# A change to a kernel

A Trainium2 kernel in raw Bass. Each change is traced through the code before it is run; then its result is given, and at the end why.

## The inputs

From the reference program:

~~~python
kernel_name = 'mk_adaln_ffn_d4_seqx_r8_fb1cd3'
~~~

The reference program's inputs, by name, type and shape:

~~~text
x: float32 [4, 256, 256]
fside_BxSxS_0: float32 [4, 256, 256]
cond_512: float32 [4, 64]
L0_cond_w: float32 [256]
L0_cond_u: float32 [256]
L0_ffn_w_gate: float32 [1024, 256]
L0_ffn_w_up: float32 [1024, 256]
L0_ffn_w_down: float32 [256, 1024]
L1_cond_w: float32 [256]
L1_cond_u: float32 [256]
L1_ffn_rw1: float32 [256, 128]
L1_ffn_rw2: float32 [128, 8]
L1_ffn_w1: float32 [8, 256, 1024]
L1_ffn_b1: float32 [8, 1024]
L1_ffn_w2: float32 [8, 1024, 256]
L1_ffn_b2: float32 [8, 256]
L2_cond_w: float32 [256]
L2_cond_u: float32 [256]
L2_ffn_wq_gate: int32 [704, 256]
L2_ffn_s_gate: float32 [704]
L2_ffn_wq_up: int32 [704, 256]
L2_ffn_s_up: float32 [704]
L2_ffn_wq_down: int32 [256, 704]
L2_ffn_s_down: float32 [256]
L3_cond_w: float32 [256]
L3_cond_u: float32 [256]
L3_ffn_ln_w: float32 [256]
L3_ffn_ln_b: float32 [256]
L3_ffn_W1: float32 [1024, 256]
L3_ffn_b1: float32 [1024]
L3_ffn_W2: float32 [256, 1024]
L3_ffn_b2: float32 [256]
~~~

## The kernel

This version passes the check below. Parts that the changes do not touch are left out, as marked.

~~~python
from contextlib import ExitStack
import concourse.bass as bass
from concourse import mybir
P = 128
ALU = mybir.AluOpType
ACT = mybir.ActivationFunctionType
F32 = mybir.dt.float32
F32R = mybir.dt.float32r
BF16 = mybir.dt.bfloat16
I32 = mybir.dt.int32
I16 = mybir.dt.int16
U32 = mybir.dt.uint32
AX = mybir.AxisListType
MAGIC = 1.5 * 2.0 ** 23
def bass_adaln_ffn_stack(nc: bass.Bass, A, out: bass.AP):
    B, S, C = A["x_bsc"].shape[0], 256, 256
    NT = B * S
    T = NT // P
# ... lines 19 to 22 left out
    E = A["moe_w1"].shape[0]
# ... lines 24 to 30 left out
    RING = 3
    TILES = 2 * NT // P + E - 1
    with ExitStack() as ctx:
# ... lines 34 to 84 left out
        EW = W2_AT + IC * C
# ... lines 86 to 103 left out
        res = big[:, 4864:5888].bitcast(BF16).rearrange("p (t c) -> p t c", t=T)
# ... lines 105 to 113 left out
        ob = big[:, 12800:13312].bitcast(BF16).rearrange("p (t c) -> p t c", t=4)
        b1t = big[:, 13312:13824].bitcast(BF16)
        w3nat = [ek[:].rearrange("p k t -> p (k t)"), ekv[:].rearrange("p k t -> p (k t)")]
        w3q = v[:].rearrange("p k t -> p (k t)").bitcast(BF16).rearrange("p (m n) -> p m n", m=2)
# ... lines 118 to 165 left out
        rowi = sb("rowi", [P, TILES], U32)
        rowo = sb("rowo", [P, TILES], U32)
        row_c = sb("row_c", [P, 3, TILES])
        of_tile = sb("of_tile", [P, TILES + 1])
        last_e = sb("last_e", [P, 3, E])
        last_w2 = sb("last_w2", [P, C])
        last_g = sb("last_g", [P, IC])
        nti = small[:, 72:80]
        tend = small[:, 80:88]
        tbase = small[:, 88:96]
        iota_t = sb("iota_t", [P, TILES])
        tcmp_all = sb("tcmp", [P, 24, E])
        tcmp = tcmp_all[:, 0:TILES]
        ex3 = small[:, 864:1120].rearrange("p (k n) -> p k n", k=4)
        ex_w = [ex3, tcmp_all[:].rearrange("p t e -> p (t e)").rearrange("p (k n) -> p k n", k=3)]
        te_ = sb("te_", [P, 3, TILES])
        table = sb("table", [P, 2 * TILES + E], I32)
        crow_i = sb("crow_i", [P, 1], U32)
        sgu = small[:, 848:860].rearrange("p (m c) -> p m c", m=2)
        st3 = small[:, 1120:1168].rearrange("p (t s) -> p t s", t=T)
        mv3 = small[:, 1168:1184].rearrange("p (t s) -> p t s", t=T)
        pexp = small[:, 1184:1192]
        hrT = db
        NAMES = """zeroed ld_sgu ld_v ld_small ld_w ld_w3 ld_cb y1_ready y1_tr cum_ready
            table_ready rowo_ready xt_ready xt_copy h1_ready ld_b2
            yo_ready ld_v1 ld_wgu ld_wd ld_x ld_router ld_l2 ld_l3rows consts iota_done
            act_step dve_step pool_step tf_sum tf_ready tf2_ready decay_ready sx_ready ek_raw ek_ready ekv_ready clamped euk_ready
            ratio_ready gv0_ready swept den_ps num_ps dc_ready n3_taken r0_ready num_used wabs wabs_sum wscale_ready w_ternary y0_ready
            stat_sq stat_max stat_tok pow_ready scale_ready q_magic q_tr qT_ready gu_ready
            silu_ready z_ready sq2 amax2 rms2_in rms2_pow scale2 q2_magic q2_tr q2T_ready
            down_ready x_l0 sig1 yT_ready rh_ready rh_gelu logits lg_shift lg_exp last_gelu last_sum last_ps last_row  masks_ready             gate_ready gcT_tr gcT_ready ps1_ready ps2_ready bias_ready l1_done             w3q w3t w3_copy l2_int xt2_tr sig2 y2_ready y2h_ready y2T_ready gu2_ready silu2_ready h2_ready down2 x_l2             r3_tr r3_copy sig3 y3_ready var3 pow3 hq3 hq3_tr hq3T u3_ready a3_ready g3_ready q3_ready
            q3_tr q3T_ready d3_ready ob_ready x_done stored w3_copy2 r3_copy2 bias_added br_ready b1_ready ld_b1 b1_turned b1s_ready w1_ready y1_stored a_ready b_ready rows_ps rows_ready ek_free zero_row""".split()
        s = {n: sem(n) for n in NAMES}
        ld_xg = [sem(f"ld_xg_{i}") for i in range(3)]
        yg_stored = [sem(f"yg_stored_{i}") for i in range(2)]
        ld_yr = [sem(f"ld_yr_{p}") for p in range(G)]
        block = ctx.enter_context(nc.Block())
        HP2 = HC2 // 2
        turns = ["x0"]
        for p in range(G):
            turns += [(p, c, m) for c in range(HP2) for m in range(2)]
            if p == 0:
                turns += [f"x{q}" for q in range(1, G)]
        bias_banks = (3, 4, 5, 7)
        last_bank = (ps[6], ps[3])
        def bank_of(turn):
            return ps[turns.index(turn) % 3]
        def freed(turn):
            n = turns.index(turn) - 3
            if n < 0:
                return None
            last = turns[n]
            if isinstance(last, str):
                return "sig2", int(last[1]) + 1
            return ("h2_ready" if last[2] else "silu2_ready"), HP2 * last[0] + last[1] + 1
        def tile_cols(i):
            return slice(i * P, (i + 1) * P)
        def down_bank(i):
            return ps[4][:, 0:C] if i == T - 1 else ps[2][:, (i % 2) * C:(i % 2 + 1) * C]
        def add_down(dve, ve, i):
            dve.wait_ge(s["down_ready"], i + 1 if i >= T - 2 else 2 * (i // 2) + 2)
            ve.scalar_tensor_tensor(x[:, i], down_bank(i), fx[:, 1, i:i + 1], x[:, i],
                                    ALU.mult, ALU.add).then_inc(s["x_l0"], 1)
        def transpose_w3(pe, te):
            pe.wait_ge(s["w3q"], 2)
            for b in range(4):
                bank = ps[b][:].bitcast(BF16)
                for j in range(8):
                    if b < 2:
                        src = w3q[:, 0, j * C + b * P:j * C + (b + 1) * P]
                    else:
                        c, k = 4 * (b - 2) + j // 2, j % 2
                        src = w3q[:, 1, k * H3:(k + 1) * H3].rearrange("p (i r) -> p r i", r=HC3)[:, c]
                    ins = te.transpose(bank[:, j * P:(j + 1) * P], src, identb[:])
                ins.then_inc(s["w3t"], 1)
        @block.sync
        def _(sp):
            sp.dma_start(cond[:], A["cond"].unsqueeze(0).to_broadcast([P, B, A["cond"].shape[1]])).then_inc(s["ld_small"], 16)
            sp.dma_start(wu[:], A["wu_cols"]).then_inc(s["ld_small"], 16)
            kT = A["kT"].rearrange("(k p) t -> p k t", p=P)
            sp.dma_start(v[:, 0], kT[:, 0]).then_inc(s["ld_v"], 16)
            sp.dma_start(v[:, 1], kT[:, 1]).then_inc(s["ld_v1"], 16)
            for m, n in enumerate(("gateT", "upT")):
                sp.dma_start(wgu[:, m], A[n].rearrange("(k p) h -> p k h", p=P)).then_inc(s["ld_wgu"], 16)
            sp.dma_start(wd, A["downT"].rearrange("(c p) n -> p c n", p=P)).then_inc(s["ld_wd"], 16)
            sp.dma_start(x[:], A["x_bsc"].rearrange("b (s p) c -> p (b s) c", p=P)).then_inc(s["ld_x"], 16)
            sp.dma_start(rw1[:], A["rw1"].rearrange("(k p) n -> p k n", p=P)).then_inc(s["ld_router"], 16)
            sp.dma_start(rw2[:], A["rw2"]).then_inc(s["ld_router"], 16)
            sp.dma_start(cb[E:2 * E, :], A["moe_b2"]).then_inc(s["ld_b2"], 16)
            sp.dma_start(sgu, A["s_gu"]).then_inc(s["ld_sgu"], 16)
            sp.wait_ge(s["zeroed"], 1)
            sp.dma_start(Y1[0:1, :], zeros[0:1, :]).then_inc(s["zero_row"], 16)
            sp.wait_ge(s["x_l0"], T)
            sp.dma_start(b1r, A["moe_b1"]).then_inc(s["ld_b1"], 16)
            for e in range(E):
                if e == RING:
                    sp.wait_ge(s["table_ready"], 1)
                if e >= RING:
                    last = sp.value_load(table[0:1, 2 * TILES + e - RING:2 * TILES + e - RING + 1], min_val=1, max_val=TILES)
                    sp.wait_ge(s["ps2_ready"], last)
                at = (e % RING) * EW
                sp.dma_start(big[:, at:at + W2_AT].rearrange("p (k i) -> p k i", k=KC),
                             A["moe_w1"][e].rearrange("(k p) i -> p k i", p=P)).then_inc(s["ld_w"], 16)
                sp.dma_start(big[:, at + W2_AT:at + EW].rearrange("p (c n) -> p c n", c=IC),
                             A["moe_w2"][e].rearrange("(c p) n -> p c n", p=P)).then_inc(s["ld_w"], 16)
                sp.wait_ge(s["ld_w"], 32 * (e + 1))
            sp.wait_ge(s["last_row"], 1)
            sp.dma_start(cb[E - 1:E, :], last_w2[E - 1:E, :]).then_inc(s["ld_cb"], 16)
            for b in range(2):
                sp.wait_ge(yg_stored[b], 16 * ((TILES + 1 - b) // 2))
            sp.dma_start(cb[0:E - 1, :], YT[1 + 2 * NT:2 * NT + E, :]).then_inc(s["ld_cb"], 16)
            sp.wait_ge(s["ratio_ready"], 4)
            sp.wait_ge(s["ps1_ready"], 2 * TILES)
            for p in range(G):
                for k in range(2):
                    at = 1 + k * NT + 2 * p * P
                    sp.dma_start(yr[k][:, 2 * p:2 * p + 2], YT[at:at + 2 * P, :].rearrange("(t p) c -> p t c", p=P)).then_inc(ld_yr[p], 16)
            out_v = out.rearrange("b (s p) c -> p (b s) c", p=P)
            for i in range(T):
                sp.wait_ge(s["x_done"], i + 1)
                sp.dma_start(out_v[:, i], x[:, i]).then_inc(s["stored"], 16)
            sp.wait_ge(s["stored"], 16 * T)
        @block.gpsimd
        def _(pool):
            gp = nc.gpsimd
            steps = [0]
            def link(ins):
                steps[0] += 1
                ins.then_inc(s["pool_step"], 1)
                pool.wait_ge(s["pool_step"], steps[0])
            gp.memset(zeros[:], 0.0).then_inc(s["zeroed"], 1)
            gp.memset(tri[:], 1.0)
            gp.memset(reset, 1.0)
            gp.memset(fresh, 1.0)
            gp.memset(identf[:], 0.0)
            gp.memset(nident, 0.0)
            gp.memset(onesf[:], 1.0)
            gp.memset(magic[:, 0:1], MAGIC)
            gp.memset(magic[:, 1:2], -MAGIC)
            gp.memset(pexp, -0.5)
            for w in (decay0[0], decay0[1], template):
                gp.memset(w[:, 0:NT + 1:S], 0.0)
            link(gp.iota(cand[:, 0, :].bitcast(I32), pattern=[[1, E]], base=0, channel_multiplier=0))
            gp.tensor_copy(iota_e, cand[:, 0, :].bitcast(I32))
            link(gp.iota(crow_i[:].bitcast(I32), pattern=[[0, 1]], base=0, channel_multiplier=1))
            gp.tensor_copy(iota_p[:, 0:1], crow_i[:].bitcast(I32))
            link(gp.iota(rowi[:, 0:1].bitcast(I32), pattern=[[0, 1]], base=1, channel_multiplier=1))
            gp.tensor_copy(iota_p[:, 1:2], rowi[:, 0:1].bitcast(I32))
            link(gp.iota(xg[:, 0, 0:P].bitcast(I32), pattern=[[1, P]], base=0, channel_multiplier=0))
            gp.tensor_copy(iota_r[:], xg[:, 0, 0:P].bitcast(I32))
            link(gp.iota(xg[:, 1, 0:2 * T].bitcast(I32), pattern=[[1, 2 * T]], base=0, channel_multiplier=0))
            gp.tensor_copy(iota_i[:], xg[:, 1, 0:2 * T].bitcast(I32).rearrange("p (k t) -> p k t", k=2))
            link(gp.iota(table[:, 0:TILES], pattern=[[1, TILES]], base=0, channel_multiplier=0))
            gp.tensor_copy(iota_t[:], table[:, 0:TILES])
            gp.affine_select(out=tri[:], in_=tri[:], compare_op=ALU.is_gt, fill=0.0, base=0,
                             pattern=[[1, P]], channel_multiplier=-1)
            gp.memset(reset.rearrange("p (e t) -> p e t", t=T)[:, :, 0:1], 0.0)
            gp.memset(fresh.rearrange("p (t e) -> p t e", e=E)[:, :, 0:1], 0.0).then_inc(s["iota_done"], 1)
            link(gp.affine_select(out=identf[:], in_=identf[:], compare_op=ALU.not_equal, fill=1.0, base=0,
                                  pattern=[[-1, P]], channel_multiplier=1))
            gp.affine_select(out=nident, in_=nident, compare_op=ALU.not_equal, fill=-1.0, base=0,
                             pattern=[[-1, P]], channel_multiplier=1)
            gp.tensor_copy(identb[:], identf[:]).then_inc(s["consts"], 1)
            def power(i, src_sem, n, dst, src, dst_sem):
                pool.wait_ge(src_sem, n)
                gp.tensor_tensor(dst, src, pexp[:, 0:dst.shape[1]], ALU.pow).then_inc(dst_sem, 1)
# ... lines 332 to 334 left out
            for b in range(T // 2):
                pool.wait_ge(s["y1_ready"], b + 1)
                gp.dma_start(Y1[1 + 2 * b * P:1 + (2 * b + 2) * P, :].rearrange("(t p) c -> p t c", p=P),
# ... lines 338 to 341 left out
            def bias_term(n):
                if n == 0:
                    link(gp.memset(pick[:], 0.0))
                    for row in (0, 64, 96):
                        link(gp.memset(pick[row:row + 1, :], 1.0))
                    pool.wait_ge(s["ld_l3rows"], 16 * 5)
                    link(gp.tensor_copy(br, brf))
                elif n == 4:
                    gp.tensor_copy(br[96:P], brf[96:P]).then_inc(s["br_ready"], 1)
                    pool.wait_ge(s["br_ready"], 1)
                elif n == 2:
                    link(gp.tensor_copy(br[64:P], brf[64:P]))
                else:
                    part = slice(64, P) if n == 1 else slice(96, P)
                    link(gp.tensor_tensor(brf[part], brf[part], br[part], ALU.subtract))
            for j in range(TILES + 5):
                if j < TILES:
                    if j >= 3:
                        pool.wait_ge(s["xt_ready"], j - 2)
                    gp.indirect_dma_start(out=xg[:, j % 3], out_offset=None, in_=Y1,
                                          in_offset=bass.IndirectOffsetOnAxis(ap=rowi[:, j:j + 1], axis=0)).then_inc(ld_xg[j % 3], 16)
                if j == 5:
                    pool.wait_ge(s["rowo_ready"], 1)
                if j >= 6:
                    pool.wait_ge(yg_stored[(j - 6) % 2], 16 * ((j - 6) // 2 + 1))
                if j >= TILES:
                    if j == TILES:
                        for b in range(3):
                            pool.wait_ge(ld_xg[b], 16 * ((TILES + 2 - b) // 3))
                        bias_term(0)
                    if j < TILES + 4:
                        bias_term(j - TILES + 1)
                if j >= 5:
                    pool.wait_ge(s["yo_ready"], j - 4)
                    gp.indirect_dma_start(out=YT, out_offset=bass.IndirectOffsetOnAxis(ap=rowo[:, j - 5:j - 4], axis=0),
# ... lines 377 to 382 stand in the diff
            steps = [0]
            def link(ins):
                steps[0] += 1
                ins.then_inc(s["act_step"], 1)
                act.wait_ge(s["act_step"], steps[0])
            act.wait_ge(s["ld_small"], 32)
            link(sc.activation(ew[:], wu[:, 0], ACT.Exp))
            link(sc.activation(ew[:], ew[:], ACT.Exp, scale=-1.0))
            act.wait_ge(s["tf_sum"], 1)
            sc.activation(tf[:, 1], tf[:, 0], ACT.Exp).then_inc(s["tf_ready"], 1)
            def exp_k(k):
                act.wait_ge(s["ek_raw"], k + 1)
                sc.activation(ek[:, k], ek[:, k], ACT.Exp).then_inc(s["ek_ready"], 1)
            def euk(n):
                act.wait_ge(s["clamped"], n + 1)
                sc.activation(g[:, (n // KC) % 2, n % KC], g[:, (n // KC) % 2, n % KC], ACT.Exp).then_inc(s["euk_ready"], 1)
            def decay_of(n):
                if n >= 2:
                    act.wait_ge(s["swept"], 4 if n == 2 else 12)
                sc.activation(decay0[n], template, ACT.Copy, scale=ew[:, n // KC, n % KC:n % KC + 1]).then_inc(s["decay_ready"], 1)
            def invert(n):
                if n < 3:
                    act.wait_ge(s["dc_ready"], n + 1)
                else:
                    act.wait_ge(s["n3_taken"], 2)
                link(sc.activation(r0[n], dc[n % 2], ACT.Ln))
                sc.activation(r0[n], r0[n], ACT.Exp, scale=-1.0).then_inc(s["r0_ready"], 1)
# ... lines 410 to 478 left out
            def evict(i):
                for h in range(2):
                    act.wait_ge(s["q2_tr"], 2 * i + h + 1)
                    if i >= 2:
                        act.wait_ge(s["down_ready"], i - 1)
# ... lines 484 to 507 left out
            for i in range(T):
                act.wait_ge(s["x_l0"], i + 1)
                sc.activation(y1[:, i], x[:, i], ACT.Sigmoid).then_inc(s["sig1"], 1)
            for h in range(2):
                for k in range(KC):
                    act.wait_ge(s["y1_tr"], 2 * h + k + 1)
                    sc.activation(yT[:, k, h * 512:(h + 1) * 512], ps[4 + 2 * h + k][:], ACT.Copy).then_inc(s["yT_ready"], 1)
            for h in range(2):
                act.wait_ge(s["rh_ready"], h + 1)
                sc.activation(hrT[:, h * 512:(h + 1) * 512], ps[h][:], ACT.Gelu).then_inc(s["rh_gelu"], 1)
            act.wait_ge(s["lg_shift"], 1)
            sc.activation(pr, lg, ACT.Exp).then_inc(s["lg_exp"], 1)
            for n in range(4, 2 * L):
                euk(n)
            def copy_gcT(h):
                act.wait_ge(s["gcT_tr"], h + 1)
                sc.activation(gcT[:, h * 512:(h + 1) * 512], ps[6][0:2 * E, :], ACT.Copy).then_inc(s["gcT_ready"], 1)
            def copy_w1(j):
                at = act.value_load(table[0:1, j:j + 1], min_val=0, max_val=(RING - 1) * EW)
                landed = act.value_load(table[0:1, TILES + j:TILES + j + 1], min_val=32, max_val=32 * E)
                act.wait_ge(s["ld_w"], landed)
                if j >= 3:
                    act.wait_ge(s["ps1_ready"], 2 * (j - 3) + 2)
                elif j == 2:
                    act.wait_ge(s["y1_stored"], 16 * (T // 2))
                sc.activation(w1c[j % 3], big[:, bass.ds(at, W2_AT)], ACT.Copy).then_inc(s["w1_ready"], 1)
# ... lines 534 to 537 left out
            def copy_xT(j):
                act.wait_ge(s["xt_ready"], j + 1)
                if j >= 2:
                    act.wait_ge(s["ps1_ready"], 2 * (j - 1))
                sc.activation(ygT[:, j % 2].rearrange("p k t -> p (k t)"), ps[0][:, 0:C], ACT.Copy).then_inc(s["xt_copy"], 1)
            def gelu_tile(j):
                if j >= 2:
                    act.wait_ge(s["ps2_ready"], j - 1)
                for c in range(IC):
                    if c % 4 == 0:
                        act.wait_ge(s["ps1_ready"], 2 * j + c // 4 + 1)
# ... lines 549 to 552 left out
            def store_yo(j):
                act.wait_ge(s["ps2_ready"], j + 1)
# ... lines 555 to 561 left out
            sc.activation(last_g[:], b1s[:, :, TILES], ACT.Gelu).then_inc(s["last_gelu"], 1)
# ... lines 563 to 594 left out
            act.wait_ge(s["last_ps"], 1)
            sc.activation(last_w2[0:E, :], ps[6][0:E, 0:C], ACT.Copy).then_inc(s["last_row"], 1)
            store_yo(TILES - 1)
            for b in range(2, 4):
                act.wait_ge(s["w3t"], b + 1)
                sc.activation(w3T[:, 1, (b - 2) * 1024:(b - 1) * 1024], ps[b][:].bitcast(BF16), ACT.Copy).then_inc(s["w3_copy2"], 1)
            for b in range(2, 4):
                act.wait_ge(s["r3_tr"], b + 1)
                sc.activation(r3t[:, 2 * b:2 * b + 2].rearrange("p t c -> p (t c)"), ps[4 + b][:], ACT.Copy).then_inc(s["r3_copy2"], 1)
            def sigmoid_l2(p):
                act.wait_ge(s["xt2_tr"], p + 1)
                sc.activation(yT[:, :, 256 * p:256 * (p + 1)], bank_of(f"x{p}")[:].rearrange("p (k t) -> p k t", k=KC),
                              ACT.Sigmoid).then_inc(s["sig2"], 1)
            def head_y2(p):
                act.wait_ge(s["y2_ready"], p + 1)
                if p >= 2:
                    act.wait_ge(s["gu2_ready"], HC2 * (p - 1))
                sc.activation(y2r[:, p % 2, 0], yT[:, :, 256 * p:256 * (p + 1)], ACT.Copy).then_inc(s["y2h_ready"], 1)
            def sigmoid_l3(p):
                act.wait_ge(s["x_l2"], p + 1)
                if p >= 2:
                    act.wait_ge(s["y3_ready"], p - 1)
                sc.activation(y3[p % 2], x[:, 2 * p:2 * p + 2].rearrange("p t c -> p (t c)"), ACT.Sigmoid).then_inc(s["sig3"], 1)
            def silu_l2(p, c):
                n = HP2 * p + c
                act.wait_ge(s["gu2_ready"], 2 * n + 1)
                if n >= 3:
                    act.wait_ge(s["h2_ready"], n - 2)
# ... lines 623 to 625 left out
                ins.then_inc(s["silu2_ready"], 1)
            def copy_hqT(p):
                act.wait_ge(s["hq3_tr"], p + 1)
                sc.activation(hqT[p % 2], ps[6][:].bitcast(BF16)[:, 0:512].rearrange("p (k t) -> p k t", k=KC),
                              ACT.Copy).then_inc(s["hq3T"], 1)
            def copy_u3(i):
                for h in range(2):
                    act.wait_ge(s["u3_ready"], 2 * i + h + 1)
                    if i >= 2:
                        act.wait_ge(s["g3_ready"], i - 1)
                    sc.activation(a3[i % 2][:, h * 512:(h + 1) * 512], ps[4 + h][:], ACT.Copy).then_inc(s["a3_ready"], 1)
            def gelu_l3(i):
                act.wait_ge(s["a3_ready"], 2 * i + 2)
                if i >= 2:
                    act.wait_ge(s["q3_ready"], i - 1)
                sc.activation(gl3[i % 2], a3[i % 2], ACT.Gelu_apprx_tanh).then_inc(s["g3_ready"], 1)
            def copy_q3T(i):
                act.wait_ge(s["q3_tr"], i + 1)
                if i >= 2:
                    act.wait_ge(s["d3_ready"], i - 1)
                sc.activation(q3T[i % 2], ps[6][:].bitcast(BF16).rearrange("p (c t) -> p c t", c=HC3),
                              ACT.Copy).then_inc(s["q3T_ready"], 1)
            def copy_last(h):
                act.wait_ge(s["q3_tr"], T + h)
                act.wait_ge(s["d3_ready"], T - 2)
                sc.activation(q3T[(T - 1) % 2][:, 4 * h:4 * h + 4], last_bank[h][:].bitcast(BF16)[:, 0:4 * P].rearrange("p (c t) -> p c t", c=4),
                              ACT.Copy).then_inc(s["q3T_ready"], 1)
            def copy_ob(i):
                act.wait_ge(s["d3_ready"], i + 1)
                if i >= 4:
                    act.wait_ge(s["x_done"], 2 * (i // 2) - 2)
                sc.activation(ob[:, i % 4], ps[7][:, 0:C], ACT.Copy).then_inc(s["ob_ready"], 1)
            act.wait_ge(s["ld_sgu"], 16)
            sigmoid_l2(0)
            head_y2(0)
            sc.preload_act_table(ACT.Silu)
            for p in range(G):
                if p >= 2:
                    copy_hqT(p - 2)
                if p >= 1:
                    sigmoid_l3(p - 1)
                if p == 1:
                    sigmoid_l2(3)
                if p >= 1:
                    sc.preload_act_table(ACT.Silu)
                silu_l2(p, 0)
                if p >= 2:
                    copy_u3(2 * p - 4)
                silu_l2(p, 1)
                if p >= 2:
                    copy_u3(2 * p - 3)
                silu_l2(p, 2)
                if p >= 2:
                    sc.preload_act_table(ACT.Gelu_apprx_tanh)
                    gelu_l3(2 * p - 4)
                if p >= 3:
                    copy_q3T(2 * p - 6)
                if p >= 2:
                    gelu_l3(2 * p - 3)
                if p == 1:
                    head_y2(3)
# ... lines 687 to 722 left out
        def _(dve):
            ve = nc.vector
            steps = [0]
            def link(ins):
                steps[0] += 1
                ins.then_inc(s["dve_step"], 1)
                dve.wait_ge(s["dve_step"], steps[0])
# ... lines 730 to 784 left out
            def y0_of(n):
                d = dc[n]
                dve.wait_ge(s["num_ps"], n + 1)
                for h in range(2):
                    c = slice(h * 512, (h + 1) * 512)
# ... lines 790 to 795 left out
            def rt1_of(n, b, src):
                c = slice((n % KC) * P, (n % KC + 1) * P)
                return ve.scalar_tensor_tensor(rt1[:, 2 * b:2 * b + 2, c], dc[n % 2][:, b * 256:(b + 1) * 256].rearrange("p (t c) -> p t c", t=2),
                                               tf[:, 0, b:b + 1], src.rearrange("p (t c) -> p t c", t=2), ALU.mult, ALU.mult)
            def late_ratio(n):
# ... lines 801 to 820 left out
                for b in range(B):
                    c = slice(b * S, (b + 1) * S)
# ... lines 823 to 862 left out
            int8_scale(slice(0, T), 1)
# ... lines 864 to 899 left out
            for p in range(T // 2):
                a, b = 2 * p, 2 * p + 1
                c = slice(a, a + 2)
# ... lines 903 to 939 left out
            for b in range(T // 2):
                dve.wait_ge(s["sig1"], 2 * b + 2)
# ... lines 942 to 955 left out
            dve.wait_ge(s["logits"], 1)
            l_ps = ps[2][:, 0:T * E].rearrange("p (t e) -> p t e", t=T)
            link(ve.tensor_reduce(rmax, l_ps, AX.X, ALU.max))
            ve.tensor_tensor(lg, l_ps, rmax.unsqueeze(2).to_broadcast([P, T, E]), ALU.subtract).then_inc(s["lg_shift"], 1)
# ... lines 960 to 964 left out
            dve.wait_ge(s["lg_shift"], 1)
            link(ve.tensor_scalar(cand, lg, 0.0, None, ALU.is_equal))
            first_of(0)
            dve.wait_ge(s["lg_exp"], 1)
# ... lines 969 to 972 left out
            ve.tensor_tensor(msum.rearrange("p (e t) -> p t e", t=T), mask[:, :, 0], mask[:, :, 1], ALU.add).then_inc(s["masks_ready"], 1)
# ... lines 974 to 998 left out
            for k in range(2):
                c = slice(k * T, (k + 1) * T)
# ... lines 1001 to 1037 left out
            ve.tensor_tensor(gate, gate, coef, ALU.add).then_inc(s["gate_ready"], 1)
# ... lines 1039 to 1046 left out
            for m in range(2):
# ... lines 1048 to 1053 left out
                ve.tensor_tensor(w3q[:, m].rearrange("p (n j) -> p n j", j=32), w3v, half, ALU.subtract).then_inc(s["w3q"], 1)
            dve.wait_ge(s["ld_l2"], 48)
            dve.wait_ge(s["w3q"], 2)
# ... lines 1057 to 1062 left out
            ve.tensor_tensor(qd, qd, sdrow.unsqueeze(1).to_broadcast([P, HC2, C]), ALU.mult).then_inc(s["l2_int"], 1)
            dve.wait_ge(s["last_gelu"], 1)
            dve.wait_ge(s["ld_w"], 32 * E)
            for c in range(IC):
                at = (E - 1) % RING * EW + W2_AT + c * C
                if c == 0:
                    ins = ve.tensor_scalar(last_w2[:], big[:, at:at + C], last_g[:, c:c + 1], None, ALU.mult)
                else:
                    link(ins)
                    ins = ve.scalar_tensor_tensor(last_w2[:], big[:, at:at + C], last_g[:, c:c + 1], last_w2[:], ALU.mult, ALU.add)
            ins.then_inc(s["last_sum"], 1)
            for b in range(2):
                dve.wait_ge(s["w3t"], b + 1)
                ve.tensor_copy(w3T[:, 0, b * 1024:(b + 1) * 1024], ps[b][:].bitcast(BF16)).then_inc(s["w3_copy"], 1)
            for b in range(2):
                dve.wait_ge(s["r3_tr"], b + 1)
                ve.tensor_copy(r3t[:, 2 * b:2 * b + 2].rearrange("p t c -> p (t c)"), ps[4 + b][:]).then_inc(s["r3_copy"], 1)
# ... lines 1080 to 1084 left out
            def combine(p):
                dve.wait_ge(s["bias_ready"], p + 1)
                ve.tensor_tensor(pair(x, p), pair(x, p), ps[bias_banks[p]][:], ALU.add).then_inc(s["bias_added"], 1)
                for i in (2 * p, 2 * p + 1):
# ... lines 1089 to 1091 left out
                    ve.scalar_tensor_tensor(x[:, i], yr[1][:, i], top[:, 1, i:i + 1], x[:, i], ALU.mult, ALU.add).then_inc(s["l1_done"], 1)
            def scale_y2(p):
                dve.wait_ge(s["sig2"], p + 1)
                c = slice(256 * p, 256 * (p + 1))
                ve.tensor_tensor(yT[:, :, c], yT[:, :, c], ratio[:, 0, :, c], ALU.mult).then_inc(s["y2_ready"], 1)
            def rest_y2(p):
                dve.wait_ge(s["y2h_ready"], p + 1)
                c = slice(256 * p, 256 * (p + 1))
                if p >= 2:
                    dve.wait_ge(s["gu2_ready"], HC2 * (p - 1))
                ve.tensor_tensor(y2r[:, p % 2, 1], yT[:, :, c], y2r[:, p % 2, 0].bitcast(F32), ALU.subtract).then_inc(s["y2T_ready"], 1)
            def gate_l2(p, c):
                n = HP2 * p + c
                dve.wait_ge(s["silu2_ready"], n + 1)
                dve.wait_ge(s["gu2_ready"], 2 * n + 2)
                if p >= 2:
                    dve.wait_ge(s["down2"], p - 1)
                ve.tensor_tensor(h2T[p % 2][:, 2 * c:2 * c + 2].rearrange("p c t -> p (c t)"), bank_of((p, c, 1))[:],
                                 silu2[n % 3], ALU.mult).then_inc(s["h2_ready"], 1)
            def add_l2(p):
                dve.wait_ge(s["down2"], p + 1)
                dve.wait_ge(s["l1_done"], 2 * p + 2)
                ve.tensor_tensor(pair(x, p), pair(x, p), ps[3][:], ALU.add).then_inc(s["x_l2"], 1)
            step_of = {}
            def mark(name, ins):
                steps[0] += 1
                ins.then_inc(s["dve_step"], 1)
                step_of[name] = steps[0]
            def after(name):
                dve.wait_ge(s["dve_step"], step_of[name])
            def norm_in(p):
                dve.wait_ge(s["sig3"], p + 1)
                dve.wait_ge(s["r3_copy"], 2)
                dve.wait_ge(s["r3_copy2"], 2)
                ve.tensor_tensor(pair(res, p), y3[p % 2], pair(r3t, p), ALU.mult).then_inc(s["y3_ready"], 1)
            def norm_stats(p):
                dve.wait_ge(s["y3_ready"], p + 1)
                for i in (2 * p, 2 * p + 1):
                    ins = ve.bn_stats(st3[:, i], res[:, i])
                mark("stats", ins)
            def norm_var(p):
                after("stats")
# ... lines 1134 to 1136 left out
                ve.tensor_scalar(ss[:, 2 * p:2 * p + 2], mv3[:, 2 * p:2 * p + 2, 1], 1e-5, None, ALU.add).then_inc(s["var3"], 1)
            def norm_center(p):
                for t in range(2):
                    ins = ve.scalar_tensor_tensor(xh[:, t], res[:, 2 * p + t], mv3[:, 2 * p + t, 0:1], lnw, ALU.subtract, ALU.mult)
                mark("center", ins)
            def norm_apply(p):
                after("center")
                dve.wait_ge(s["pow3"], p + 1)
                for t in range(2):
                    ins = ve.scalar_tensor_tensor(hb[:, t], xh[:, t], r_[:, 2 * p + t:2 * p + t + 1], lnb, ALU.mult, ALU.add)
                mark("norm", ins)
# ... lines 1148 to 1151 left out
            def norm_max(p):
                after("norm")
                mark("htop", ve.tensor_reduce(htop, hb3, AX.X, ALU.max, apply_absolute_value=True))
            def norm_exp(p):
                after("htop")
                mark("hexp", ve.tensor_scalar(htop.bitcast(I16), htop.bitcast(I16), 0x7F80, None, ALU.bitwise_and))
            def norm_unit(p):
                after("hexp")
                mark("hunit", ve.tensor_scalar(hunit.bitcast(I16), htop.bitcast(I16), 7.0 * 128, 6.0 * 128, ALU.max, ALU.subtract))
            def norm_inverse(p):
                after("hunit")
                mark("hinverse", ve.tensor_scalar(hinverse.bitcast(I16), hunit.bitcast(I16), -1.0, 254.0 * 128, ALU.mult, ALU.add))
            def norm_scaled(p):
                after("hinverse")
                mark("hscaled", ve.tensor_tensor(hb3, hb3, hinverse.unsqueeze(2).to_broadcast([P, 16, 32]), ALU.mult))
            def norm_round(p):
                after("hscaled")
                mark("hround", ve.tensor_scalar(hb.bitcast(I16), hb, 127.0, None, ALU.min))
            def norm_quant(p):
                after("hround")
                if p >= 2:
                    dve.wait_ge(s["hq3_tr"], p - 1)
                ve.tensor_tensor(hq[p % 2].rearrange("p t (n j) -> p (t n) j", j=32), hb3.bitcast(I16),
                                 hunit.unsqueeze(2).to_broadcast([P, 16, 32]), ALU.mult).then_inc(s["hq3"], 1)
            by_block = [P, 32, 4]
            low, high = slice(0, HC3 // 2), slice(HC3 // 2, HC3)
# ... lines 1178 to 1185 left out
            def by_unit(w, half=slice(0, HC3)):
                return w.rearrange("p (r i) -> p r i", r=HC3)[:, half]
            def gelu_max(i):
                dve.wait_ge(s["g3_ready"], i + 1)
                if i >= 2:
                    dve.wait_ge(s["q3_ready"], i - 1)
                mark(("top", i), ve.tensor_reduce(top_of(i), gl3[i % 2].rearrange("p (r n q) -> p n r q", r=HC3, q=4), AX.XY, ALU.max,
                                                  apply_absolute_value=True))
            def gelu_exp(i):
                after(("top", i))
                top = top_of(i).bitcast(I16)
                mark(("exp", i), ve.tensor_scalar(top, top, 0x7F80, None, ALU.bitwise_and))
            def gelu_unit(i):
                after(("exp", i))
                mark(("unit", i), ve.tensor_scalar(unit_of(i).bitcast(I16).rearrange("p (n q) -> p n q", q=4),
                                                   top_of(i).bitcast(I16).unsqueeze(2).to_broadcast(by_block), 7.0 * 128, 6.0 * 128,
                                                   ALU.max, ALU.subtract))
            def gelu_inverse(i):
                after(("unit", i))
                mark(("inverse", i), ve.tensor_scalar(inverse_of(i).bitcast(I16), unit_of(i).bitcast(I16), -1.0, 254.0 * 128, ALU.mult, ALU.add))
            def gelu_scaled(i, half=slice(0, HC3)):
                after(("inverse", i))
                n = half.stop - half.start
                mark(("scaled", i), ve.tensor_tensor(by_unit(scaled_of(i), half), by_unit(gl3[i % 2], half),
                                                     inverse_of(i).unsqueeze(1).to_broadcast([P, n, P]), ALU.mult))
            def gelu_round(i, half=slice(0, HC3)):
                after(("scaled", i))
                t = scaled_of(i)[:, half.start * P:half.stop * P]
                mark(("round", i), ve.tensor_scalar(t.bitcast(I16), t, 127.0, None, ALU.min))
            def gelu_quant(i, half=slice(0, HC3)):
                after(("round", i))
                n = half.stop - half.start
                if i >= 2:
# ... lines 1219 to 1232 stand in the diff
            def finish_tile(i):
                after(("sum", i))
                ve.tensor_tensor(x[:, i], x[:, i], ob[:, i % 4], ALU.add).then_inc(s["x_done"], 1)
            dve.wait_ge(s["ld_sgu"], 16)
            combine(0)
            scale_y2(0)
            rest_y2(0)
            combine(1)
            gate_l2(0, 0)
            gate_l2(0, 1)
            combine(2)
            gate_l2(0, 2)
            scale_y2(1)
            combine(3)
            rest_y2(1)
            scale_y2(2)
            add_l2(0)
            rest_y2(2)
            norm_in(0)
            norm_stats(0)
            norm_var(0)
            gate_l2(1, 0)
            norm_center(0)
            norm_apply(0)
            gate_l2(1, 1)
            norm_max(0)
            scale_y2(3)
# ... lines 1260 to 1295 left out
                gelu_scaled(2 * p - 4)
                gelu_exp(2 * p - 3)
                gelu_round(2 * p - 4)
                gelu_unit(2 * p - 3)
                gelu_quant(2 * p - 4)
                gelu_inverse(2 * p - 3)
                add_l2(p)
            gelu_scaled(T - 5)
            norm_in(G - 1)
            gelu_round(T - 5)
            norm_stats(G - 1)
            gelu_quant(T - 5)
            norm_var(G - 1)
            norm_center(G - 1)
            gelu_max(T - 4)
            norm_apply(G - 1)
            gelu_exp(T - 4)
            norm_max(G - 1)
            gelu_unit(T - 4)
            norm_exp(G - 1)
            gelu_inverse(T - 4)
            norm_unit(G - 1)
            gelu_scaled(T - 4)
            norm_inverse(G - 1)
            gelu_round(T - 4)
            norm_scaled(G - 1)
            gelu_quant(T - 4)
            norm_round(G - 1)
# ... lines 1324 to 1332 stand in the diff
            gelu_quant(T - 3)
# ... lines 1334 to 1342 stand in the diff
            gelu_round(T - 2)
            gelu_unit(T - 1)
            gelu_quant(T - 2)
            gelu_inverse(T - 1)
            gelu_scaled(T - 1, low)
            gelu_round(T - 1, low)
            gelu_quant(T - 1, low)
# ... lines 1350 to 1358 stand in the diff
        @block.tensor
        def _(pe):
            te = nc.tensor
            def add_up(bank, n, part, of_den, tiles):
                k = n % KC
                plus, minus = ((g[:, n // KC, k], ek[:, k]) if of_den else (gv0[n], ekv[:, k]))
                fwd, bwd = swept[n][0:2] if of_den else swept[n][2:4]
                if part == 0:
                    pe.wait_ge(s["ek_ready" if of_den else "ekv_ready"], k + 1)
                elif part == 1:
                    pe.wait_ge(s["euk_ready" if of_den else "gv0_ready"], n + 1)
                else:
                    pe.wait_ge(s["swept"], 4 * n + (part - 1) + (0 if of_den else 2))
                src, unit = ((minus, nident), (plus, identf[:]), (fwd, identf[:]), (bwd, identf[:]))[part]
                for i in tiles:
                    at = i - tiles[0]
                    ins = te.matmul(ps[bank + at // 4][:, (at % 4) * P:(at % 4 + 1) * P], src[:, tile_cols(i)], unit,
                                    start=(part == 0 and at % 4 == 0), stop=(part == 3 and at % 4 == 3))
                if part == 3:
                    ins.then_inc(s["den_ps" if of_den else "num_ps"], 1)
            def add_all(bank, n, of_den, tiles=tuple(range(T))):
                for part in range(4):
                    add_up(bank, n, part, of_den, tiles)
            pe.wait_ge(s["consts"], 1)
            add_all(0, 0, True)
            add_all(2, 0, False)
            pe.wait_ge(s["wabs"], 1)
            te.matmul(ps[7][:, 0:3], onesf[:], wsum, start=True, stop=True).then_inc(s["wabs_sum"], 1)
# ... lines 1387 to 1419 left out
            def down(i):
                pe.wait_ge(s["q2T_ready"], 2 * i + 2)
                if i >= 2:
                    pe.wait_ge(s["x_l0"], 2 * (i // 2))
                for c in range(HC0):
                    ins = te.matmul(down_bank(i), q2T[i % 2][:, c], wd_t[:, c], start=(c == 0), stop=(c == HC0 - 1))
                ins.then_inc(s["down_ready"], 1)
# ... lines 1427 to 1489 left out
            for h in range(2):
                pe.wait_ge(s["yT_ready"], 2 * h + 2)
                for k in range(KC):
                    ins = te.matmul(ps[h][:], rw1[:, k], yT[:, k, h * 512:(h + 1) * 512], start=(k == 0), stop=(k == KC - 1))
                ins.then_inc(s["rh_ready"], 1)
            for i in range(T):
                pe.wait_ge(s["rh_gelu"], i // 4 + 1)
                ins = te.matmul(ps[2][:, i * E:(i + 1) * E], hrT[:, tile_cols(i)], rw2[:], start=True, stop=True)
            ins.then_inc(s["logits"], 1)
            pe.wait_ge(s["masks_ready"], 1)
# ... lines 1500 to 1511 left out
            def turn_gates(h):
                pe.wait_ge(s["gate_ready"], 1)
                if h:
                    pe.wait_ge(s["gcT_ready"], 1)
# ... lines 1516 to 1519 left out
                ins.then_inc(s["gcT_tr"], 1)
# ... lines 1521 to 1527 left out
            def down_tile(j, at):
# ... lines 1529 to 1531 left out
                for c in range(IC):
                    ins = te.matmul(ps[5 + 2 * (j % 2)][:, 0:C], hT[j % 2][:, c], big[:, bass.ds(at + (W2_AT + c * C), C)],
                                    start=(c == 0), stop=(c == IC - 1))
                ins.then_inc(s["ps2_ready"], 1)
# ... lines 1536 to 1545 left out
            for j in range(TILES):
                at = pe.value_load(table[0:1, j:j + 1], min_val=0, max_val=(RING - 1) * EW)
# ... lines 1548 to 1551 left out
                for c in range(IC):
# ... lines 1553 to 1555 left out
                    if c % 4 == 3:
                        ins.then_inc(s["ps1_ready"], 1)
# ... lines 1558 to 1563 left out
                before = at
            pe.wait_ge(s["last_sum"], 1)
            te.matmul(ps[6][0:E, 0:C], last_e[:, 0], last_w2[:], start=True, stop=True).then_inc(s["last_ps"], 1)
# ... lines 1567 to 1570 left out
            ratio_to_tokens(3, 4, s["r3_tr"])
            pe.wait_ge(s["w3_copy"], 2)
            pe.wait_ge(s["w3_copy2"], 2)
            pe.wait_ge(s["r3_copy"], 2)
# ... lines 1575 to 1578 left out
            pe.wait_ge(s["gcT_ready"], 2)
            def bias(p):
                for i in (2 * p, 2 * p + 1):
                    ins = te.matmul(ps[bias_banks[p]][:, (i % 2) * C:(i % 2 + 1) * C], gcT[:, tile_cols(i)], cb[:], start=True, stop=True)
                ins.then_inc(s["bias_ready"], 1)
            def x_to_channels(p):
                pe.wait_ge(s["l1_done"], 2 * p + 2)
# ... lines 1586 to 1592 left out
                ins.then_inc(s["xt2_tr"], 1)
            def gate_up_l2(p, c, m):
# ... lines 1595 to 1597 left out
                for part in range(2):
                    if c == 0 and m == 0:
                        pe.wait_ge(s["y2T_ready" if part else "y2h_ready"], p + 1)
# ... lines 1601 to 1605 left out
                ins.then_inc(s["gu2_ready"], 1)
            def down_l2(p, t):
                if p >= 1 and t == 0:
                    pe.wait_ge(s["x_l2"], p)
                pe.wait_ge(s["h2_ready"], HP2 * (p + 1))
# ... lines 1611 to 1613 left out
                if t:
                    ins.then_inc(s["down2"], 1)
            def norm_to_channels(p):
                pe.wait_ge(s["hq3"], p + 1)
                if p >= 1:
                    pe.wait_ge(s["hq3T"], p)
# ... lines 1620 to 1625 left out
                ins.then_inc(s["hq3_tr"], 1)
            def up_l3(i):
                pe.wait_ge(s["hq3T"], i // 2 + 1)
                for h in range(2):
                    if i >= 1:
                        pe.wait_ge(s["a3_ready"], 2 * i - 1 + h)
# ... lines 1632 to 1636 left out
                    te.matmul(ps[4 + h][:], pick[:], b1t[:, h * 512:(h + 1) * 512], start=False, stop=True).then_inc(s["u3_ready"], 1)
            def turn_l3(i):
                pe.wait_ge(s["q3_ready"], i + 1)
                if i % 2 == 0 and i // 2 + 2 <= G:
                    pe.wait_ge(s["hq3T"], i // 2 + 2)
# ... lines 1642 to 1646 left out
            def down_l3(i):
                pe.wait_ge(s["q3T_ready"], i + 1)
                if i >= 1:
                    pe.wait_ge(s["ob_ready"], i)
# ... lines 1651 to 1655 left out
            def turn_last(h):
                pe.wait_ge(s["q3_ready"], T + h)
                pe.wait_ge(s["q3T_ready"], T - 1)
                if h:
                    pe.wait_ge(s["x_l2"], G)
# ... lines 1661 to 1664 left out
            def down_last():
                pe.wait_ge(s["ob_ready"], T - 1)
# ... lines 1667 to 1680 left out
            pe.wait_ge(s["l2_int"], 1)
# ... lines 1682 to 1738 left out
def kernel(**inputs):
# ... lines 1740 to 1743 left out
    B, S, C = a["x"].shape
# ... lines 1745 to 1784 left out
~~~

## The check

Each version is built for the chip and then run in the instruction-level simulator with its race detector on. The run must end, and the outputs must be finite and agree with the reference within bounds. A version can fail by a data race, a semaphore race, a deadlock, NaN or inf, wrong values, a read of memory that it has not written, or a refusal by the build. The simulator fills memory that was never written with NaN and refuses most reads of bytes that still belong to an earlier tile. The race detector takes semaphore waits and drains, with what follows from them, as order. Queue order serves between TensorE's matmuls and transposes, except in the row-tile case below; on another engine it does not order a compute instruction's write after an earlier compute instruction's read, whatever the distance. It also counts as data races, when nothing orders them, two engines on one PSUM bank and 32-partition quadrant, reads included; two matmuls from different row tiles of one tiling mode into one bank and quadrant; and two Pool instructions in which different Q7 cores both read or both write the same 16 partitions, the cores being counted from each operand's start partition. A wait on an engine's compute instruction covers its earlier compute instructions. Most reads of SBUF or PSUM bytes last written under another tensor's name are refused, padding included.

## Change 1, to the kernel above

~~~diff
--- before.py
+++ after.py
@@ -377,6 +377,12 @@
                                           in_=yo[:, (j - 5) % 2], in_offset=None).then_inc(yg_stored[(j - 5) % 2], 16)
             for p in range(G):
                 power(p, s["var3"], p + 1, r_[:, 2 * p:2 * p + 2], ss[:, 2 * p:2 * p + 2], s["pow3"])
+            for i in range(0, T - 2, 2):
+                pool.wait_ge(s["ob_ready"], i + 2)
+                at = slice(i, i + 2)
+                tiles = slice(i % 4, i % 4 + 2)
+                link(gp.tensor_tensor(ob[:, tiles], ob[:, tiles], res[:, at], ALU.add))
+                gp.tensor_tensor(x[:, at], x[:, at], ob[:, tiles], ALU.add).then_inc(s["x_done"], 2)
         @block.scalar
         def _(act):
             sc = nc.scalar
@@ -1219,14 +1225,6 @@
                     dve.wait_ge(s["q3_tr"], i - 1)
                 ve.tensor_tensor(by_unit(q3[i % 2], half), by_unit(scaled_of(i), half).bitcast(I16),
                                  unit_of(i).unsqueeze(1).to_broadcast([P, n, P]), ALU.mult).then_inc(s["q3_ready"], 1)
-            def pair_of(w, i):
-                return w[:, i:i + 2].rearrange("p t c -> p (t c)")
-            def finish_sum(i):
-                dve.wait_ge(s["ob_ready"], i + 2)
-                mark("sum", ve.tensor_tensor(pair_of(ob, i % 4), pair_of(ob, i % 4), pair_of(res, i), ALU.add))
-            def finish_pair(i):
-                after("sum")
-                ve.tensor_tensor(pair_of(x, i), pair_of(x, i), pair_of(ob, i % 4), ALU.add).then_inc(s["x_done"], 2)
             def tile_sum(i):
                 dve.wait_ge(s["ob_ready"], i + 1)
                 mark(("sum", i), ve.tensor_tensor(ob[:, i % 4], ob[:, i % 4], res[:, i], ALU.add))
@@ -1324,9 +1322,7 @@
             gelu_max(T - 3)
             norm_quant(G - 1)
             gelu_exp(T - 3)
-            finish_sum(0)
             gelu_unit(T - 3)
-            finish_pair(0)
             gelu_inverse(T - 3)
             gelu_scaled(T - 3)
             gelu_round(T - 3)
@@ -1334,9 +1330,7 @@
             gelu_max(T - 2)
             gelu_exp(T - 2)
             gelu_unit(T - 2)
-            finish_sum(2)
             gelu_inverse(T - 2)
-            finish_pair(2)
             gelu_max(T - 1)
             gelu_scaled(T - 2)
             gelu_exp(T - 1)
@@ -1350,9 +1344,7 @@
             gelu_scaled(T - 1, high)
             gelu_round(T - 1, high)
             gelu_quant(T - 1, high)
-            finish_sum(4)
             tile_sum(T - 2)
-            finish_pair(4)
             finish_tile(T - 2)
             tile_sum(T - 1)
             finish_tile(T - 1)
~~~

### Trace

1. Hunks in the diff's order.
 - Hunk 1 adds a loop at the end of the Pool block. For i in 0, 2, 4 it waits on `ob_ready`, adds `res` into `ob`, adds `ob` into `x`, and increments `x_done` by 2. It uses `pool_step` through `link`.
 - Hunk 2 deletes `pair_of`, `finish_sum` and `finish_pair` from the Vector block.
 - Hunks 3 and 4 remove the calls for pairs 0 and 2.
 - Hunk 5 removes the calls for pair 4. `tile_sum` and `finish_tile` for T - 2 and T - 1 remain on Vector.

2. Sizes. The loads put two token tiles in each of `G` pairs, and `bias_banks` has four entries. `st3` takes 48 columns as T rows of 6, so T = 8 and G = 4. The added loop `range(0, T - 2, 2)` gives i = 0, 2, 4, and Vector keeps tiles 6 and 7.

3. Operand shapes and legality. `ob[:, tiles]` takes slots 0:2, 2:4 and then 0:2 again, each [P, 2, C]. `res[:, at]` and `x[:, at]` have the same shape. `ob` is a bf16 view of `big`, as is `res`, and all are in SBUF. The Trainium skill's PSUM page bars GpSimd from PSUM, but no operand here lies there. The bank `ps[7]` is still read by ScalarE in `copy_ob`. Every operand starts at partition 0 and spans 128 partitions, so each Q7 core touches only its own 16. No legality fault appears.

4. Is the Pool read-after-write on `ob` ordered? The first add goes through `link(...)`, which increments `pool_step` and waits for the running count. `steps` is the list of the same block and continues upward. The second add therefore begins after the first has completed, and this is closed.

5. Are `ob` slots safe at reuse? For i = 4 and 5, `copy_ob` waits `x_done` ≥ `2 * (i // 2) - 2` = 2. For i = 6 and 7 it waits for 4. Could a Vector increment stand in for one of Pool's here? The first Vector increment is in `finish_tile(6)`, behind `tile_sum(6)`, which waits `ob_ready` ≥ 7. That value needs `copy_ob(6)`, already past its wait for 4. So value 2 means Pool pair 0 and value 4 means Pool pairs 0 and 2. Slots 0, 1 and then 2, 3 are free when ScalarE overwrites them.

6. Are the inputs `res` and `x` ready for Pool? `ob_ready` ≥ i + 2 follows `d3_ready`, which follows `q3T_ready`, the quantised gelu, `u3_ready` and `hq3T` of that pair. That chain comes from `hq3` on Vector, after `norm_in` wrote `res`. `norm_in` itself waits on `sig3`, whose ScalarE read of `x` follows `x_l2`. The Vector writes and ScalarE reads of `x` therefore precede Pool's write. The body of `down_l3` is left out, but its printed first wait is on `q3T_ready`.

7. Does moving the work to Pool block anything? Pool reaches the loop only after `power(3)`, which waits `var3` ≥ 4. `norm_var(G - 1)` comes before `gelu_quant(4)` on Vector. `copy_ob(4)`, the first `copy_ob` to need Pool's output, itself needs tile 4's down product. Nothing Pool waits for needs `copy_ob(4)`, so no cycle appears. Removing `finish_sum` also removes Vector waits on `ob_ready`; later Vector waits on `q3_tr` and `g3_ready` do not lean on them. `after("sum")` had only `finish_pair` as its user, while `finish_tile` uses `("sum", i)`.

8. Who now increments `x_done`? Pool adds 2 three times, and Vector adds 1 twice through `.then_inc(s["x_done"], 1)`. The total is 8, so `sp.wait_ge(s["x_done"], i + 1)` can be met up to i = 7 and the final store is reached.

9. Is Vector's increment for tile 6 ordered after Pool's increment for pair 4? In the earlier text both came from Vector: `finish_pair(4)` stood before `finish_tile(T - 2)` on that engine. Now `tile_sum(6)` waits only `ob_ready` ≥ 7. `copy_ob(6)` needs `d3_ready` ≥ 7 and `x_done` ≥ 4. `d3_ready` for tile 6 needs `ob_ready` ≥ 6, a ScalarE copy, not Pool's add. Pool pair 4 also starts from `ob_ready` ≥ 6. From there Pool's two adds and the chain `copy_ob(6)`, `tile_sum(6)`, `finish_tile(6)` run side by side. No printed Vector wait names `pool_step`, or an `x_done` value above 4.

10. The sync engine by hand. The waits for 1 and 2 need Pool pair 0, and those for 3 and 4 need Pool pair 2. The wait for 5, at i = 4, has two ways to be met. Pool pair 4 takes the count from 4 to 6, or Vector tile 6 takes it from 4 to 5. In the second case SP stores `x[:, 4]` while Pool's add may not have landed. The wait for 6 can be met by 4 plus Vector's two increments, and `x[:, 5]` has the same exposure. The wait for 7 needs all of Pool's six plus at least one from Vector. The wait for 8 needs everything.

11. How would it show? On a likely timeline Pool finishes pair 4 first, because Vector is still in the gelu work of tile 7 before `tile_sum(T - 2)`. Values would then be right, and the store of tile 4 would follow Pool's add in that run. The unordered increments of two engines on one semaphore, with a threshold either can satisfy, exist on any timeline. If Vector came first, the store of `x[:, 4]` against Pool's write would also be a data race, with the same root.

12. Weighing. Operands, slot reuse, input ordering and progress all close. The fault left is `x_done` with two unordered incrementers, which makes the SP waits for 5 and 6 ambiguous. The race detector is expected to report this as a semaphore race, ahead of a data race on `x[:, 4]`, which depends on timing. Wrong values are improbable.

Verdict before the run: it fails with a semaphore race (chance of passing: 5 in 100).

### Result

The version failed with a semaphore race.

~~~text
SemaphoreRace: DVE (I-2950) increments semaphore 224:x_done from 6 to 7 and is not ordered after SP (I-167)'s wait for it >= 5, which can be met by Pool (I-485) (incremented it to 6) and also by this update: on hardware the wait may pass after either.
~~~

## Trying a fix

Step 9 found this fault, and step 10 named SP's wait for 5. Pool I-485 is pair 4's add, taking `x_done` to 6; DVE I-2950 is tile 6's, from 6 to 7. This repair orders Vector's increments after Pool's three, which one wait in `finish_tile` does.

~~~diff
--- before.py
+++ after.py
@@ -1231,4 +1231,5 @@
             def finish_tile(i):
                 after(("sum", i))
+                dve.wait_ge(s["x_done"], i)
                 ve.tensor_tensor(x[:, i], x[:, i], ob[:, i % 4], ALU.add).then_inc(s["x_done"], 1)
             dve.wait_ge(s["ld_sgu"], 16)
~~~

Tile 6 now waits for 6, reachable only by Pool's three increments, and tile 7 for 7, so Vector's increments follow those that SP's earlier waits count. Pool's own increments are ordered by `link`. A deadlock is the new risk, but Pool pair 4 needs `ob_ready` of 6, and Vector has issued all the gelu work by then. A hidden race in the partly omitted code is the remaining doubt. Chance of passing: 90 in 100.

The patched version passed the check.

The run confirms the extra wait: the check is clean, with no deadlock, though the patched version was not run on a chip. The patch cures the fault and keeps Pool's adds. It gives up the overlap of Vector's last two adds into `x`, and of `tile_sum(T - 1)` between them, with Pool's pair 4. Tile 7's wait for 7 is order beyond need, since it stands behind tile 6's. A semaphore of Pool's own, for `copy_ob` and SP's first six waits, with SP's last two waits on `x_done` for 1 and 2, should also do.

## Why change 1 failed

The rule is settled for waits for at least a count: an increment that the wait did not count, but whose amount could meet it in place of one it counted, is safe only when ordered after the wait or after the increments it counted. Before the change, the order of one engine's own increments gave that.

A chip could be harmed: engines run unsynchronised, per the Trainium skill's "Trainium Architecture — The Big Picture", so SP could store `x[:, 4]` before Pool's add. That order was not run.

The trace in hindsight. The forecast was right, and by the real cause: steps 9 and 10 decided it, and Pool came first, as step 11 expected.

Step 7 is false in "Nothing Pool waits for needs `copy_ob(4)`": the added loop at i = 4 waits for `ob_ready` ≥ 6, which includes `copy_ob(4)`. There is still no cycle, since `copy_ob(4)` needs, of the added loop, only pair 0.

Steps 6 and 9 relied on printed waits of `down_l3`, whose matmul lines are left out. The patched version keeps the Pool adds, which settles for the check the doubts on operands, slots, inputs and progress in steps 3 to 7.

To carry over. When part of a loop's work moves to another engine but still increments the old shared semaphore, list every incrementer and test whether each threshold can be met by a different, unordered mix of them.
